# Differential attention with hash-routed expert feed-forward gate on normalised tokens

A Trainium2 kernel in Tile, and a series of changes to it. Each change is traced through the code, then its result is given.

The kernel normalises 8 batches of 512 tokens, projects them to queries, keys and values, and stages the queries and keys as bfloat16 pieces through `scr_q` and `scr_k`. Routing sorts tokens by a hash of two normalised features into at most 39 slots of 128, and `expert_setup` packs each expert's weights into a record of `scr_e`. The main loop runs 16 attention groups; between their matmuls it steps the row-maximum generator, the attention output work in `fill` and the expert slots in `back`. Each slot gathers its tokens from `scr_x`, loads two adjacent expert records and stores to `scr_y`; `finish` gathers the result, gates the attention output with it and adds the input. Tiles live in tagged pools whose slots are handed out at first writes, and the waits between engines and DMAs are built from the accesses recorded in code order.

## The inputs

The reference program's inputs, by name, type and shape:

~~~text
L0_attn_hidden_states: float32 [8, 512, 128]
L0_attn_Wq: float32 [128, 128]
L0_attn_bq: float32 [128]
L0_attn_Wk: float32 [128, 128]
L0_attn_bk: float32 [128]
L0_attn_Wv: float32 [128, 128]
L0_attn_bv: float32 [128]
L0_attn_Wo: float32 [128, 128]
L0_attn_bo: float32 [128]
L0_attn_lambda_q1: float32 [16]
L0_attn_lambda_k1: float32 [16]
L0_attn_lambda_q2: float32 [16]
L0_attn_lambda_k2: float32 [16]
L0_attn_ln_w: float32 [128]
L0_attn_ln_b: float32 [128]
L0_ffn_W1: float32 [8, 128, 512]
L0_ffn_b1: float32 [8, 512]
L0_ffn_W2: float32 [8, 512, 128]
L0_ffn_b2: float32 [8, 128]
~~~

## The kernel

This version passes the check below.

~~~python
from collections import deque
from contextlib import ExitStack
import concourse.bass as bass
import concourse.tile as tile
from concourse import bass_utils, mybir
from concourse.masks import make_identity
from concourse._compat import with_exitstack
F32 = mybir.dt.float32
F16 = mybir.dt.float16
BF = mybir.dt.bfloat16
I32 = mybir.dt.int32
AF = mybir.ActivationFunctionType
ALU = mybir.AluOpType
AX = mybir.AxisListType
PSUM = bass.MemoryType.PSUM
P = 128
NB = 8
S = 512
D = 128
NH = 8
HD = 16
NJ = 4
NT = NB * NJ
E = 8
FF = 512
NFC = FF // P
EPS = 1e-5
LAMBDA_INIT = 0.8
NU = (NT * P + E * (P - 1)) // P
NUP = 40
XS = 256.0
WS = 256.0
HS = XS * WS
RW2 = FF
RB1 = RW2 + FF
RCC = RB1 + 2 * NFC
REC = RCC + D
@with_exitstack
def kernel_body(
    ctx: ExitStack,
    tc: tile.TileContext,
    x, Wq, bq, Wk, bk, Wv, bv, Wo, bo, lq1, lk1, lq2, lk2, ln_w, ln_b,
    W1, b1, W2, b2, out,
):
    nc = tc.nc
    scr_q = nc.dram_tensor("scr_q", [NB, 6, P, S], BF, kind="Internal").ap()
    scr_k = nc.dram_tensor("scr_k", [NB, 6, P, S], BF, kind="Internal").ap()
    scr_m = nc.dram_tensor("scr_m", [2 * NB, 2, 4 * NJ, P], BF, kind="Internal").ap()
    scr_s = nc.dram_tensor("scr_s", [NB, P, NJ, D], F32, kind="Internal").ap()
    scr_x = nc.dram_tensor("scr_x", [NT * P, D], F32, kind="Internal").ap()
    scr_y = nc.dram_tensor("scr_y", [NU * P, D], F32, kind="Internal").ap()
    scr_e = nc.dram_tensor("scr_e", [E + 1, P, REC], F32, kind="Internal").ap()
    cst = ctx.enter_context(tc.tile_pool(name="cst", bufs=1))
    res = ctx.enter_context(tc.tile_pool(name="res", bufs=1))
    wk2 = ctx.enter_context(tc.tile_pool(name="wk2", bufs=2))
    wk3 = ctx.enter_context(tc.tile_pool(name="wk3", bufs=3))
    epool = ctx.enter_context(tc.tile_pool(name="epool", bufs=8))
    wpool = ctx.enter_context(tc.tile_pool(name="wpool", bufs=3))
    p_sc = ctx.enter_context(tc.tile_pool(name="p_sc", bufs=2, space=PSUM))
    p_mx = ctx.enter_context(tc.tile_pool(name="p_mx", bufs=2, space=PSUM))
    p_av = ctx.enter_context(tc.tile_pool(name="p_av", bufs=1, space=PSUM))
    p_h = ctx.enter_context(tc.tile_pool(name="p_h", bufs=1, space=PSUM))
    p_m = ctx.enter_context(tc.tile_pool(name="p_m", bufs=2, space=PSUM))
    def mtile(name, shape=None, dt=F32):
        return p_m.tile(shape or [P, 512], dt, tag="m", name=name)
    def const(name, shape, dt=F32):
        return cst.tile(shape, dt, tag=name, name=name)
    xt = {}
    def load_x(b):
        xt[b] = wk3.tile([P, NJ, D], F32, tag="xin", name=f"xin{b}", bufs=4)
        nc.sync.dma_start(xt[b], x[b].rearrange("(p j) d -> p j d", j=NJ))
    load_x(0)
    wq_sb = const("wq_sb", [P, D])
    wk_sb = const("wk_sb", [P, D])
    wv_sb = const("wv_sb", [P, D])
    wo_sb = const("wo_sb", [P, D])
    nc.scalar.dma_start(wq_sb, Wq)
    nc.scalar.dma_start(wk_sb, Wk)
    qkb = const("qkb", [P, 2])
    nc.scalar.dma_start(qkb[:, 0:1], bq.rearrange("(p o) -> p o", o=1))
    nc.scalar.dma_start(qkb[:, 1:2], bk.rearrange("(p o) -> p o", o=1))
    lam_in = const("lam_in", [P, 4, HD])
    for i, l in enumerate((lq1, lk1, lq2, lk2)):
        nc.scalar.dma_start(lam_in[:, i, :], l.partition_broadcast(P))
    nc.scalar.dma_start(wv_sb, Wv)
    bv_bc = const("bv_bc", [P, D])
    nc.scalar.dma_start(bv_bc, bv.partition_broadcast(P))
    load_x(1)
    nc.sync.dma_start(wo_sb, Wo)
    lnwb = const("lnwb", [P, 2])
    nc.sync.dma_start(lnwb[:, 0:1], ln_w.rearrange("(p o) -> p o", o=1))
    nc.sync.dma_start(lnwb[:, 1:2], ln_b.rearrange("(p o) -> p o", o=1))
    bo_bc = const("bo_bc", [P, D])
    nc.sync.dma_start(bo_bc, bo.partition_broadcast(P))
    for b in range(2, 4):
        load_x(b)
    b1row = const("b1row", [E * NFC, P])
    nc.sync.dma_start(b1row, b1.rearrange("e (c p) -> (e c) p", p=P))
    ident = const("ident", [P, P])
    make_identity(nc, ident)
    ident16 = const("ident16", [P, P], BF)
    nc.vector.tensor_copy(ident16, ident)
    iota_i = const("iota_i", [P, P], I32)
    nc.gpsimd.iota(iota_i, pattern=[[1, P]], base=0, channel_multiplier=0)
    iota_f = const("iota_f", [P, P])
    nc.vector.tensor_copy(iota_f, iota_i)
    iota_b = const("iota_b", [P, P], BF)
    nc.vector.tensor_copy(iota_b, iota_i)
    pid_i = const("pid_i", [P, 1], I32)
    nc.gpsimd.iota(pid_i, pattern=[[0, 1]], base=0, channel_multiplier=1)
    pid_f = const("pid_f", [P, 1])
    nc.vector.tensor_copy(pid_f, pid_i)
    upper = const("upper", [P, P], BF)
    nc.vector.tensor_scalar(upper, iota_f, pid_f, None, op0=ALU.is_gt)
    ones16 = const("ones16", [P, P], BF)
    nc.vector.memset(ones16, 1.0)
    mhalf = const("mhalf", [P, NT])
    nc.gpsimd.memset(mhalf, -0.5)
    wqp = const("wqp", [P, HD, NH])
    wkp = const("wkp", [P, HD, NH])
    nc.vector.tensor_scalar(
        wqp, wq_sb.rearrange("p (h d) -> p d h", d=HD), 0.25, None, op0=ALU.mult
    )
    nc.vector.tensor_copy(wkp, wk_sb.rearrange("p (h d) -> p d h", d=HD))
    wqp = wqp.rearrange("p d h -> p (d h)")
    wkp = wkp.rearrange("p d h -> p (d h)")
    identp = const("identp", [P, HD, NH])
    nc.vector.tensor_copy(identp, ident.rearrange("p (h d) -> p d h", d=HD))
    pb = mtile("ps_b")
    nc.tensor.matmul(
        pb[:, :2], lhsT=identp.rearrange("p d h -> p (d h)"), rhs=qkb, start=True, stop=True
    )
    qkbp = const("qkbp", [P, 2])
    nc.vector.tensor_scalar(qkbp[:, 0:1], pb[:, 0:1], 0.25, None, op0=ALU.mult)
    nc.vector.tensor_copy(qkbp[:, 1:2], pb[:, 1:2])
    lprod = const("lprod", [P, 2, HD])
    for i in range(2):
        nc.vector.tensor_mul(lprod[:, i, :], lam_in[:, 2 * i, :], lam_in[:, 2 * i + 1, :])
    lsum = const("lsum", [P, 2])
    nc.vector.tensor_reduce(lsum, lprod, AX.X, ALU.add)
    lexp = const("lexp", [P, 2])
    nc.scalar.activation(lexp, lsum, AF.Exp)
    nlam = const("nlam", [P, 1])
    nc.vector.tensor_sub(nlam, lexp[:, 1:2], lexp[:, 0:1])
    nc.vector.tensor_scalar(nlam, nlam, LAMBDA_INIT, None, op0=ALU.subtract)
    wvm = const("wvm", [P, D // 2])
    nc.vector.scalar_tensor_tensor(
        wvm, wv_sb[:, D // 2:], nlam, wv_sb[:, :D // 2], op0=ALU.mult, op1=ALU.add
    )
    bvm = const("bvm", [P, D // 2])
    nc.vector.scalar_tensor_tensor(
        bvm, bv_bc[:, D // 2:], nlam, bv_bc[:, :D // 2], op0=ALU.mult, op1=ALU.add
    )
    NST = 3
    qst = [const(f"qst{i}", [P, NH, S], BF) for i in range(NST)]
    kst = [const(f"kst{i}", [P, NH, S], BF) for i in range(NST)]
    vag = [const(f"vag{i}", [P, NJ, 4, 32]) for i in range(NB)]
    def fixed(b):
        nc.gpsimd.memset(vag[b][:, :, :, 17:32], 0.0)
        nc.gpsimd.memset(vag[b][:, :, :, 16:17], 1.0)
    for t in kst:
        nc.vector.memset(t[96:98], 1.0)
    def rstd_of(mv, n, tag):
        ve = wk3.tile([P, n], F32, tag="ve" + tag, name="ve" + tag)
        nc.vector.tensor_scalar(ve, mv[:, :, 1], EPS, None, op0=ALU.add)
        r = wk3.tile([P, n], F32, tag="rs" + tag, name="rs" + tag)
        nc.gpsimd.tensor_tensor(r, ve, mhalf[:, :n], op=ALU.pow)
        return r
    def norm_tiles(src, dst, tag, first):
        st = wk3.tile([P, NJ, 6], F32, tag="st" + tag, name="st" + tag)
        mv = wk3.tile([P, NJ, 2], F32, tag="mv" + tag, name="mv" + tag)
        for j in range(NJ):
            nc.vector.bn_stats(st[:, j, :], src[:, j, :])
        for j in range(NJ):
            nc.vector.bn_aggr(mv[:, j, :], st[:, j, :])
        r = rstd_of(mv, NJ, tag)
        nm = wk3.tile([P, NJ], F32, tag="nm" + tag, name="nm" + tag)
        nc.vector.tensor_scalar(nm, mv[:, :, 0], -1.0, None, op0=ALU.mult)
        for j in range(NJ):
            eng = nc.vector if first else nc.gpsimd
            eng.tensor_scalar(
                dst[:, j, :], src[:, j, :], nm[:, j:j + 1], r[:, j:j + 1],
                op0=ALU.add, op1=ALU.mult,
            )
    s01 = const("s01", [P, NT])
    def layer_norm(b):
        if b + 3 < NB and b > 0:
            load_x(b + 3)
        xs = xt.pop(b)
        xn = epool.tile([P, NJ, D], F32, tag="e", name=f"xn{b}")
        norm_tiles(xs, xn, "x", b == 0)
        nc.vector.tensor_tensor(
            s01[:, b * NJ:(b + 1) * NJ], xn[:, :, 0], xn[:, :, 1], op=ALU.add
        )
        nc.sync.dma_start(
            scr_x[b * NJ * P:(b + 1) * NJ * P].rearrange("(j p) d -> p j d", p=P),
            xn,
        )
        return xn
    def prep(b, xn):
        tr = mtile(f"ps_t{b}")
        for j in range(NJ):
            nc.tensor.transpose(tr[:, j * P:(j + 1) * P], xn[:, j, :], ident)
        xT = wk2.tile([P, S], F32, tag="xT", name=f"xT{b}")
        nc.scalar.copy(xT, tr)
        yield
        for w, bi, scr in ((wqp, 0, scr_q), (wkp, 1, scr_k)):
            ps = mtile(f"ps_qk{b}_{bi}")
            nc.tensor.matmul(ps, lhsT=w, rhs=xT, start=True, stop=True)
            pl = wk2.tile([P, 3, S], BF, tag="pl", name=f"pl{b}_{bi}")
            r1 = wk2.tile([P, S], F32, tag="r1", name=f"r1{b}_{bi}")
            nc.scalar.activation(pl[:, 0, :], ps, AF.Identity, bias=qkbp[:, bi:bi + 1])
            nc.vector.scalar_tensor_tensor(
                r1, ps, qkbp[:, bi:bi + 1], pl[:, 0, :], op0=ALU.add, op1=ALU.subtract
            )
            nc.gpsimd.tensor_scalar(
                pl[:, 1, :], r1, 1.0, 0.0, op0=ALU.mult, op1=ALU.add
            )
            nc.gpsimd.tensor_tensor(pl[:, 2, :], r1, pl[:, 1, :], op=ALU.subtract)
            yield
            pick = (0, 0, 0, 1, 1, 2) if bi == 0 else (0, 1, 2, 0, 1, 0)
            sv = scr[b].rearrange("t p s -> p t s")
            if bi == 0:
                nc.sync.dma_start(sv[:, 0:3, :], pl[:, 0:1, :].to_broadcast([P, 3, S]))
                nc.sync.dma_start(sv[:, 3:5, :], pl[:, 1:2, :].to_broadcast([P, 2, S]))
                nc.sync.dma_start(sv[:, 5:6, :], pl[:, 2:3, :])
            else:
                nc.sync.dma_start(sv[:, 0:3, :], pl)
                nc.sync.dma_start(sv[:, 3:5, :], pl[:, 0:2, :])
                nc.sync.dma_start(sv[:, 5:6, :], pl[:, 0:1, :])
            yield
        pv = mtile(f"ps_v{b}")
        for j in range(NJ):
            nc.tensor.matmul(
                pv[:, j * 64:(j + 1) * 64], lhsT=xT[:, j * P:(j + 1) * P], rhs=wvm,
                start=True, stop=True,
            )
        nc.vector.tensor_tensor(
            vag[b][:, :, :, 0:HD],
            pv[:, :NJ * 64].rearrange("p (j h d) -> p j h d", j=NJ, d=HD),
            bvm.rearrange("p (h d) -> p h d", d=HD).unsqueeze(1).to_broadcast([P, NJ, 4, HD]),
            op=ALU.add,
        )
        fixed(b)
        yield
    def load_stacks(b):
        for dst, scr in ((qst, scr_q), (kst, scr_k)):
            nc.sync.dma_start(
                dst[b % NST][0:96].rearrange("p h s -> p (h s)"),
                scr[b].rearrange("t (d h) s -> (t d) (h s)", h=NH),
            )
    def rowmax(gm):
        b, g = gm // 2, gm % 2
        qs, ks = qst[b % NST], kst[b % NST]
        mx = wk2.tile([P, 4 * NJ], F32, tag="mx", name=f"mx{gm}")
        for h in range(4 * g, 4 * g + 4):
            for j in range(NJ):
                ps = p_mx.tile([P, S], F32, tag="mx", name=f"ps_mx{b}_{h}_{j}")
                nc.tensor.matmul(
                    ps, lhsT=qs[0:96, h, j * P:(j + 1) * P], rhs=ks[0:96, h, :],
                    start=True, stop=True,
                )
                i = (h % 4) * NJ + j
                nc.vector.tensor_reduce(mx[:, i:i + 1], ps, AX.X, ALU.max)
                if h % 4 == 3 and j == NJ - 1:
                    break
                yield
        nm = wk2.tile([P, 2, 4 * NJ], BF, tag="nmx", name=f"nmx{gm}")
        nc.vector.tensor_scalar(nm[:, 0, :], mx, -1.0, None, op0=ALU.mult)
        nc.vector.scalar_tensor_tensor(
            nm[:, 1, :], mx, -1.0, nm[:, 0, :], op0=ALU.mult, op1=ALU.subtract
        )
        tp = mtile(f"ps_nm{gm}", [P, P], BF)
        nc.tensor.transpose(tp[0:32, :], nm.rearrange("p r c -> p (r c)"), ident16)
        nt = wk2.tile([32, P], BF, tag="nt", name=f"nt{gm}")
        nc.vector.tensor_copy(nt, tp[0:32, :])
        nc.sync.dma_start(scr_m[gm].rearrange("r c p -> (r c) p"), nt)
        nc.sync.dma_start(
            qs[96:98, 4 * g:4 * g + 4, :].rearrange("p h s -> p (h s)"),
            scr_m[gm].rearrange("r c p -> r (c p)"),
        )
        yield
    aS = {}
    def attention(gm):
        b, g = gm // 2, gm % 2
        qs, ks, va = qst[b % NST], kst[b % NST], vag[b]
        if True:
            av = p_av.tile([P, S], F32, tag="av", name=f"ps_av{b}_{g}")
            for c in range(NJ):
                es = []
                for jh in range(4):
                    h = 4 * g + jh
                    ps = p_sc.tile([P, S], F32, tag="sc", name=f"ps_sc{b}_{h}_{c}")
                    nc.tensor.matmul(
                        ps, lhsT=ks[0:98, h, c * P:(c + 1) * P], rhs=qs[0:98, h, :],
                        start=True, stop=True,
                    )
                    e = epool.tile([P, S], F32, tag="e", name=f"e{b}_{h}_{c}")
                    nc.scalar.activation(e, ps, AF.Exp)
                    es.append(e)
                    yield
                for jh in range(4):
                    nc.tensor.matmul(
                        av[32 * jh:32 * jh + 32, :], lhsT=va[:, c, jh, :], rhs=es[jh],
                        start=(c == 0), stop=(c == NJ - 1), tile_position=(0, 32 * jh),
                    )
            avs = wk2.tile([P, S], F32, tag="avs", name=f"avs{b}_{g}")
            nc.scalar.copy(avs, av)
            fill.append(attn_out(b, g, avs))
    def attn_out(b, g, avs):
        tr = mtile(f"ps_a{b}_{g}")
        for j in range(NJ):
            nc.tensor.transpose(tr[:, j * P:(j + 1) * P], avs[:, j * P:(j + 1) * P], ident)
        tv = tr.rearrange("p (j h c) -> p j h c", j=NJ, c=32)
        rd = wk2.tile([P, NJ, 4], F32, tag="rd", name=f"rd{b}_{g}")
        nc.vector.reciprocal(rd, tv[:, :, :, HD])
        if g == 0:
            aS[b] = wk2.tile([P, NJ, D], F32, tag="aS", name=f"aS{b}")
        a = aS[b]
        nc.vector.tensor_tensor(
            a[:, :, g * 64:(g + 1) * 64].rearrange("p j (h d) -> p j h d", d=HD),
            tv[:, :, :, 0:HD], rd.unsqueeze(3).to_broadcast([P, NJ, 4, HD]), op=ALU.mult,
        )
        yield
        if g == 0:
            return
        an = wk2.tile([P, NJ, D], F32, tag="an", name=f"an{b}")
        norm_tiles(a, an, "a", False)
        yield
        tr = mtile(f"ps_at{b}")
        for j in range(NJ):
            nc.tensor.transpose(tr[:, j * P:(j + 1) * P], an[:, j, :], ident)
        aT = wk2.tile([P, S], F32, tag="aT", name=f"aT{b}")
        nc.scalar.copy(aT, tr)
        yield
        po = mtile(f"ps_o{b}")
        for j in range(NJ):
            nc.tensor.matmul(
                po[:, j * P:(j + 1) * P], lhsT=aT[:, j * P:(j + 1) * P], rhs=wop,
                start=True, stop=True,
            )
        s_sb = wk2.tile([P, NJ, D], F32, tag="an", name=f"s{b}")
        nc.vector.tensor_tensor(
            s_sb, po.rearrange("p (j d) -> p j d", d=D),
            bop.unsqueeze(1).to_broadcast([P, NJ, D]), op=ALU.add,
        )
        nc.sync.dma_start(scr_s[b], s_sb)
        yield
    osc = 0.5 * (1.0 - LAMBDA_INIT)
    wop = const("wop", [P, D])
    bop = const("bop", [P, D])
    def out_proj_setup():
        nc.vector.tensor_scalar(
            wop, wo_sb, lnwb[:, 0:1], osc, op0=ALU.mult, op1=ALU.mult
        )
        lb = const("lb", [P, P])
        nc.vector.tensor_scalar(
            lb, lnwb[:, 1:2].to_broadcast([P, P]), osc, None, op0=ALU.mult
        )
        ps = mtile("ps_bo")
        nc.tensor.matmul(ps[:, :D], lhsT=lb, rhs=wo_sb, start=True, stop=True)
        nc.vector.scalar_tensor_tensor(
            bop, bo_bc, 0.5, ps[:, :D], op0=ALU.mult, op1=ALU.add
        )
    nb1 = const("nb1", [P, E, NFC])
    def expert_setup():
        ps = mtile("ps_b1")
        nc.tensor.transpose(ps[:, :E * NFC], b1row, ident[:E * NFC, :E * NFC])
        nc.vector.tensor_scalar(
            nb1.rearrange("p e c -> p (e c)"), ps[:, :E * NFC], -HS, None, op0=ALU.mult
        )
        yield
        for e in range(E):
            w1 = wk2.tile([P, FF], F32, tag="f", name=f"w1in{e}")
            w2 = wk2.tile([P, NFC, D], F32, tag="th", name=f"w2in{e}")
            b2e = wk2.tile([P, 2, D], F32, tag="b2e", name=f"b2e{e}")
            nc.sync.dma_start(w1, W1[e])
            nc.sync.dma_start(w2, W2[e].rearrange("(c p) d -> p c d", p=P))
            nc.sync.dma_start(b2e[:, 0, :], b2[e].partition_broadcast(P))
            nc.sync.dma_start(b2e[:, 1, :], b2[(e + 1) % E].partition_broadcast(P))
            rec = wpool.tile([P, REC], F32, tag="w", name=f"rec{e}")
            hl = rec[:, :RW2].bitcast(F16)
            hi, lo = hl[:, 0:FF], hl[:, FF:2 * FF]
            w2s = rec[:, RW2:RB1]
            nc.scalar.activation(hi, w1, AF.Copy, scale=WS)
            nc.vector.scalar_tensor_tensor(
                lo, w1, WS, hi, op0=ALU.mult, op1=ALU.subtract
            )
            nc.gpsimd.tensor_scalar(
                w2s, w2.rearrange("p c d -> p (c d)"), 0.5 / HS, 0.0,
                op0=ALU.mult, op1=ALU.add,
            )
            nc.vector.tensor_copy(rec[:, RB1:RB1 + NFC], nb1[:, e, :])
            nc.vector.tensor_scalar(
                rec[:, RB1 + NFC:RCC], nb1[:, e, :], -1.0, None, op0=ALU.mult
            )
            nb = wk2.tile([P, NFC, P], F32, tag="aS", name=f"nb{e}")
            nc.scalar.copy(nb, nb1[:, e, :].unsqueeze(2).to_broadcast([P, NFC, P]))
            ps = mtile(f"ps_c{e}")
            for c in range(NFC):
                nc.tensor.matmul(
                    ps[:, :D], lhsT=nb[:, c, :],
                    rhs=w2s[:, c * D:(c + 1) * D],
                    start=(c == 0), stop=(c == NFC - 1),
                )
            nc.vector.tensor_tensor(
                b2e[:, 0, :], b2e[:, 0, :], b2e[:, 1, :], op=ALU.add
            )
            nc.vector.scalar_tensor_tensor(
                rec[:, RCC:], b2e[:, 0, :], 0.5, ps[:, :D], op0=ALU.mult, op1=ALU.subtract
            )
            nc.sync.dma_start(scr_e[e], rec)
            if e == 0:
                nc.sync.dma_start(scr_e[E], rec)
            yield
    inv_i = const("inv_i", [P, NUP], I32)
    pos_i = const("pos_i", [P, NT], I32)
    grp_i = const("grp_i", [P, NUP], I32)
    def floor_nonneg(src, n, tag):
        ti = const("fi" + tag, [P, n], I32)
        nc.vector.tensor_copy(ti, src)
        tf = const("ff" + tag, [P, n])
        nc.vector.tensor_copy(tf, ti)
        gt = const("fg" + tag, [P, n])
        nc.vector.tensor_tensor(gt, tf, src, op=ALU.is_gt)
        nc.vector.tensor_sub(tf, tf, gt)
        return tf
    def routing():
        sg = const("sg", [P, NT])
        nc.vector.tensor_scalar(sg, s01, 0.0, None, op0=ALU.is_ge)
        nc.vector.tensor_scalar(sg, sg, 2.0, -1.0, op0=ALU.mult, op1=ALU.add)
        ab = const("ab", [P, NT])
        nc.vector.tensor_mul(ab, s01, sg)
        fl = floor_nonneg(ab, NT, "s")
        nc.vector.tensor_mul(fl, fl, sg)
        nc.vector.tensor_scalar(fl, fl, 32.0, None, op0=ALU.add)
        h8 = const("h8", [P, NT])
        nc.vector.tensor_scalar(h8, fl, 0.125, None, op0=ALU.mult)
        f8 = floor_nonneg(h8, NT, "h")
        hm = const("hm", [P, NT])
        nc.vector.scalar_tensor_tensor(hm, f8, -8.0, fl, op0=ALU.mult, op1=ALU.add)
        oh = const("oh", [P, E, NT])
        oh16 = const("oh16", [P, E, NT], BF)
        for g in range(E):
            nc.vector.tensor_scalar(oh[:, g, :], hm, float(g), None, op0=ALU.is_equal)
        nc.vector.tensor_copy(oh16, oh)
        yield
        rank = mtile("ps_rank")
        tot = mtile("ps_tot")
        ohf = oh16.rearrange("p g t -> p (g t)")
        nc.tensor.matmul(rank[:, :E * NT], lhsT=upper, rhs=ohf, start=True, stop=True)
        nc.tensor.matmul(tot[:, :E * NT], lhsT=ones16, rhs=ohf, start=True, stop=True)
        tots = const("tots", [P, E, NT])
        nc.vector.tensor_copy(tots.rearrange("p g t -> p (g t)"), tot[:, :E * NT])
        keep = const("keep", [P, E, NT])
        nc.vector.memset(keep, 1.0)
        nc.vector.memset(keep[:, :, 0:1], 0.0)
        cum = const("cum", [P, E, NT])
        nc.vector.tensor_tensor_scan(
            cum.rearrange("p g t -> p (g t)"), keep.rearrange("p g t -> p (g t)"),
            tots.rearrange("p g t -> p (g t)"), 0.0, op0=ALU.mult, op1=ALU.add,
        )
        tl = const("tl", [P, E])
        nc.vector.tensor_scalar(
            tl, cum[:, :, NT - 1], float(P - 1), 1.0 / P, op0=ALU.add, op1=ALU.mult
        )
        nt = floor_nonneg(tl, E, "t")
        end = const("end", [P, E])
        nc.vector.tensor_tensor_scan(
            end, keep[:, 0, 1:2].to_broadcast([P, E]), nt, 0.0, op0=ALU.mult, op1=ALU.add
        )
        beg = const("beg", [P, E])
        nc.vector.tensor_sub(beg, end, nt)
        nc.vector.tensor_scalar(beg, beg, float(P), None, op0=ALU.mult)
        at = const("at", [P, E, NT])
        nc.vector.tensor_sub(at, cum, tots)
        nc.vector.tensor_tensor(
            at, at, rank[:, :E * NT].rearrange("p (g t) -> p g t", t=NT), op=ALU.add
        )
        nc.vector.tensor_tensor(
            at, at, beg.unsqueeze(2).to_broadcast([P, E, NT]), op=ALU.add
        )
        nc.vector.tensor_mul(at, at, oh)
        pos = const("pos", [P, NT])
        nc.vector.tensor_reduce(pos, at.rearrange("p g t -> p t g"), AX.X, ALU.add)
        nc.vector.tensor_copy(pos_i, pos)
        pu = const("pu", [P, NT])
        nc.vector.tensor_scalar(pu, pos, 1.0 / P, None, op0=ALU.mult)
        pu = floor_nonneg(pu, NT, "u")
        pr = const("pr", [P, NT])
        nc.vector.scalar_tensor_tensor(
            pr, pu, -float(P), pos, op0=ALU.mult, op1=ALU.add
        )
        ge = const("ge", [P, NUP, E])
        nc.vector.tensor_tensor(
            ge, iota_f[:, :NUP].unsqueeze(2).to_broadcast([P, NUP, E]),
            end.unsqueeze(1).to_broadcast([P, NUP, E]), op=ALU.is_ge,
        )
        gs = const("gs", [P, NUP])
        nc.vector.tensor_reduce(gs, ge, AX.X, ALU.add)
        nc.vector.tensor_scalar(gs, gs, float(E - 1), None, op0=ALU.min)
        nc.vector.tensor_copy(grp_i, gs)
        yield
        ps = mtile("ps_inv")
        beq = wk2.tile([P, NT, NUP], BF, tag="r1", name="beq")
        nc.vector.tensor_tensor(
            beq, iota_b[:, :NUP].unsqueeze(1).to_broadcast([P, NT, NUP]),
            pu.unsqueeze(2).to_broadcast([P, NT, NUP]), op=ALU.is_equal,
        )
        bb = wk2.tile([P, NT, 2, NUP], BF, tag="pl2", name="bb", bufs=1)
        nc.vector.tensor_tensor(
            bb[:, :, 0, :], beq, iota_b[:, :NT].unsqueeze(2).to_broadcast([P, NT, NUP]),
            op=ALU.mult,
        )
        nc.vector.tensor_scalar(bb[:, :, 1, :], beq, pid_f, None, op0=ALU.mult)
        yield
        for t in range(NT):
            A = wk3.tile([P, P], BF, tag="A", name=f"A{t}")
            nc.vector.tensor_scalar(A, iota_b, pr[:, t:t + 1], None, op0=ALU.is_equal)
            nc.tensor.matmul(
                ps[:, :2 * NUP], lhsT=A, rhs=bb[:, t].rearrange("p r u -> p (r u)"),
                start=(t == 0), stop=(t == NT - 1),
            )
            if t % 8 == 7:
                yield
        iv = const("iv", [P, 2, NUP])
        nc.vector.tensor_copy(iv.rearrange("p r u -> p (r u)"), ps[:, :2 * NUP])
        ivf = const("ivf", [P, NUP])
        nc.vector.scalar_tensor_tensor(
            ivf, iv[:, 0, :], float(P), iv[:, 1, :], op0=ALU.mult, op1=ALU.add
        )
        nc.vector.tensor_copy(inv_i, ivf)
        yield
    slots = {}
    def slot_load(u):
        xg = wk3.tile([P, D], F32, tag="xg", name=f"xg{u}", bufs=4)
        nc.gpsimd.indirect_dma_start(
            out=xg, out_offset=None, in_=scr_x,
            in_offset=bass.IndirectOffsetOnAxis(ap=inv_i[:, u:u + 1], axis=0),
        )
        w = wpool.tile([P, 2, REC], F32, tag="w", name=f"w{u}")
        r = nc.sync.value_load(grp_i[0:1, u:u + 1], min_val=0, max_val=E - 1)
        nc.sync.dma_start(
            w, scr_e[bass.ds(r, 2)].rearrange("e p f -> p e f")
        )
        slots[u] = (xg, w)
    def slot(u):
        if u == 0:
            slot_load(0)
            slot_load(1)
        if u + 2 < NU:
            slot_load(u + 2)
        xg, w = slots.pop(u)
        tr = mtile(f"ps_x{u}")
        nc.tensor.transpose(tr[:, :P], xg, ident)
        xf = wk2.tile([P, P], F32, tag="xf", name=f"xf{u}")
        nc.scalar.activation(xf, tr[:, :P], AF.Copy, scale=XS)
        xh = wk2.tile([P, 2, P], F16, tag="xh", name=f"xh{u}")
        nc.gpsimd.tensor_scalar(xh[:, 0, :], xf, 1.0, 0.0, op0=ALU.mult, op1=ALU.add)
        nc.gpsimd.tensor_tensor(xh[:, 1, :], xf, xh[:, 0, :], op=ALU.subtract)
        yield
        hid = []
        w1 = w[:, :, :RW2].bitcast(F16)
        for e in range(2):
            ph = p_h.tile([P, FF], F32, tag="h", name=f"ps_h{u}_{e}")
            for c in range(NFC):
                for n, (wi, xi) in enumerate(((0, 0), (0, 1), (1, 0))):
                    nc.tensor.matmul(
                        ph[:, c * P:(c + 1) * P],
                        lhsT=w1[:, e, wi * FF + c * P:wi * FF + (c + 1) * P],
                        rhs=xh[:, xi, :], start=(n == 0), stop=(n == 2),
                    )
                if c == 1:
                    yield
            hd = wk2.tile([P, NFC, P], F32, tag="hd", name=f"hd{u}_{e}", bufs=3)
            if e == 0:
                nbs = w[:, 0, RB1:RB1 + NFC]
                nc.vector.tensor_tensor(
                    hd, ph.rearrange("p (c t) -> p c t", t=P),
                    nbs.unsqueeze(2).to_broadcast([P, NFC, P]), op=ALU.max,
                )
            else:
                for c in range(NFC):
                    nc.scalar.activation(
                        hd[:, c, :], ph[:, c * P:(c + 1) * P], AF.Relu,
                        bias=w[:, 1, RB1 + NFC + c:RB1 + NFC + c + 1],
                    )
            hid.append(hd)
            yield
        py = mtile(f"ps_y{u}")
        for e in range(2):
            w2s = w[:, e, RW2:RB1]
            for c in range(NFC):
                nc.tensor.matmul(
                    py[:, :D], lhsT=hid[e][:, c, :], rhs=w2s[:, c * D:(c + 1) * D],
                    start=(e == 0 and c == 0), stop=(e == 1 and c == NFC - 1),
                )
                if c == 1:
                    yield
            if e == 0:
                yield
        ys = wk3.tile([P, D], F32, tag="ys", name=f"ys{u}")
        nc.scalar.copy(ys, py[:, :D])
        nc.gpsimd.tensor_tensor(ys, ys, w[:, 0, RCC:], op=ALU.add)
        nc.sync.dma_start(scr_y[u * P:(u + 1) * P], ys)
        yield
    def finish(b):
        f = wk2.tile([P, NJ, D], F32, tag="f", name=f"f{b}")
        for j in range(NJ):
            t = b * NJ + j
            nc.gpsimd.indirect_dma_start(
                out=f[:, j, :], out_offset=None, in_=scr_y,
                in_offset=bass.IndirectOffsetOnAxis(ap=pos_i[:, t:t + 1], axis=0),
            )
        xs = wk3.tile([P, NJ, D], F32, tag="xin", name=f"xo{b}", bufs=4)
        nc.sync.dma_start(xs, x[b].rearrange("(p j) d -> p j d", j=NJ))
        sb = wk2.tile([P, NJ, D], F32, tag="aS", name=f"sb{b}")
        nc.sync.dma_start(sb, scr_s[b])
        th = wk2.tile([P, NJ, D], F32, tag="th", name=f"th{b}")
        nc.scalar.activation(th, f, AF.Tanh, scale=0.5)
        nc.vector.scalar_tensor_tensor(th, th, 1.0, f, op0=ALU.add, op1=ALU.mult)
        yield
        nc.gpsimd.tensor_tensor(th, th, sb, op=ALU.mult)
        nc.vector.tensor_tensor(xs, th, xs, op=ALU.add)
        nc.sync.dma_start(out[b].rearrange("(p j) d -> p j d", j=NJ), xs)
        yield
    fill = deque()
    back = deque()
    def take(q):
        while q:
            try:
                next(q[0])
                return True
            except StopIteration:
                q.popleft()
        return False
    def drain(gen):
        for _ in gen:
            pass
    drain(prep(0, layer_norm(0)))
    load_stacks(0)
    xns = {b: layer_norm(b) for b in range(1, NB)}
    drain(rowmax(0))
    for b in range(1, NB):
        drain(prep(b, xns[b]))
        if b < 2:
            load_stacks(b)
    out_proj_setup()
    drain(routing())
    drain(rowmax(1))
    drain(expert_setup())
    for u in range(NU):
        back.append(slot(u))
    per = 16
    total = 2 * NB * per
    n_back = NU * 9
    done = 0
    for gm in range(2 * NB):
        if gm % 2 == 0 and gm // 2 + 2 < NB:
            load_stacks(gm // 2 + 2)
        mxg = rowmax(gm + 2) if gm + 2 < 2 * NB else iter(())
        step = 0
        for _ in attention(gm):
            next(mxg, None)
            take(fill)
            step += 1
            want = (gm * per + step) * n_back // (total - 32)
            while done < want and take(back):
                done += 1
        drain(mxg)
    while take(back):
        pass
    while take(fill):
        pass
    fin = [finish(b) for b in range(NB)]
    for f in fin:
        drain(f)
_INS = ['L0_attn_hidden_states', 'L0_attn_Wq', 'L0_attn_bq', 'L0_attn_Wk', 'L0_attn_bk',
        'L0_attn_Wv', 'L0_attn_bv', 'L0_attn_Wo', 'L0_attn_bo', 'L0_attn_lambda_q1',
        'L0_attn_lambda_k1', 'L0_attn_lambda_q2', 'L0_attn_lambda_k2', 'L0_attn_ln_w',
        'L0_attn_ln_b', 'L0_ffn_W1', 'L0_ffn_b1', 'L0_ffn_W2', 'L0_ffn_b2']
_OUTS = [((8, 512, 128), 'float32')]
def kernel(**inputs):
    import numpy as _np
    import concourse.bacc as _bacc
    import concourse.tile as _tile
    from concourse import mybir as _mybir
    from concourse.bass_utils import run_bass_kernel_spmd as _run
    nc = _bacc.Bacc("TRN2", target_bir_lowering=False, num_devices=1)
    arrays, args = {}, []
    for name in _INS:
        a = _np.ascontiguousarray(inputs[name])
        if a.dtype.kind in "iu":
            a = a.astype(_np.int64)
        arrays[f"in_{name}_dram"] = a
        args.append(nc.dram_tensor(f"in_{name}_dram", a.shape, _mybir.dt.from_np(a.dtype), kind="ExternalInput").ap())
    for i, (shape, dtype) in enumerate(_OUTS):
        dt = _mybir.dt.from_np(_np.dtype(dtype))
        args.append(nc.dram_tensor(f"out_{i}_dram", shape, dt, kind="ExternalOutput").ap())
    with _tile.TileContext(nc, schedule_with_timeline_sim=True) as tc:
        kernel_body(tc, *args)
    r = _run(nc, [arrays], core_ids=[0])
    got = tuple(r.results[0][f"out_{i}_dram"] for i in range(len(_OUTS)))
    return got[0]
~~~

## The check

Each version is built for the chip and then run in the instruction-level simulator with its race detector on. The run must end, and the outputs must be finite and agree with the reference within bounds. A version can fail by a data race (a PSUM bank conflict among them), a semaphore race, a deadlock, NaN or inf, wrong values, a read of memory that it has not written, or a refusal by the build. The simulator fills memory that was never written with NaN and refuses most reads of bytes that still belong to an earlier tile. Tile gives a tile its slot at its first write; tiles of one tag take their slots in the order in which the code first writes them, while other ready work may be reordered; a deadlock over slots is found when the kernel is built.

## Change 1, to the kernel above

~~~diff
--- before.py
+++ after.py
@@ -383,7 +383,7 @@
             hi, lo = hl[:, 0:FF], hl[:, FF:2 * FF]
             w2s = rec[:, RW2:RB1]
             nc.scalar.activation(hi, w1, AF.Copy, scale=WS)
-            nc.vector.scalar_tensor_tensor(
+            nc.gpsimd.scalar_tensor_tensor(
                 lo, w1, WS, hi, op0=ALU.mult, op1=ALU.subtract
             )
             nc.gpsimd.tensor_scalar(
@@ -697,7 +697,7 @@
     for i, (shape, dtype) in enumerate(_OUTS):
         dt = _mybir.dt.from_np(_np.dtype(dtype))
         args.append(nc.dram_tensor(f"out_{i}_dram", shape, dt, kind="ExternalOutput").ap())
-    with _tile.TileContext(nc, schedule_with_timeline_sim=True) as tc:
+    with _tile.TileContext(nc) as tc:
         kernel_body(tc, *args)
     r = _run(nc, [arrays], core_ids=[0])
     got = tuple(r.results[0][f"out_{i}_dram"] for i in range(len(_OUTS)))
~~~

The change moves the computation of `lo` in `expert_setup` from the Vector engine to GpSimd, and drops `schedule_with_timeline_sim=True` from the `TileContext`. Two things are to be checked: whether `nc.gpsimd.scalar_tensor_tensor` writes into `lo` the same float16 remainder of `w1` times `WS` minus `hi`, and whether tiles sharing tag `"w"` still get and release their slots without a deadlock under the default schedule.

`hi` is written on the Scalar engine from `w1` times `WS`. The changed line then asks GpSimd for `w1` times `WS` minus `hi` in one `scalar_tensor_tensor`: one scalar, two tensors, two ALU operations. That form is an instruction of the Vector engine alone; the Trainium skill's page "VectorE: DVE Perf Modes" names it among that engine's two-input instructions. The kernel's own lines otherwise give GpSimd `tensor_tensor`, `tensor_scalar`, `memset`, `iota` and indirect DMA. The arithmetic of the line is right, but the engine named has no instruction for it.

Tag `"w"` has three slots, filled by `rec0` to `rec7` and then `w0` to `w38`. `rec3` follows `rec0`, last read by its `scr_e` stores; `w3` follows `w0`, last read by the `ys` add near the end of `slot(0)`. Each earlier tile's readers stand before the next first write, so these slots close no circle.

`drain(expert_setup())` reaches the changed line with `e` equal to 0, and the build refuses the program there.

Verdict: the build refuses it.

Result: the version was refused by the build.

~~~text
ValueError: I-1012: Engine Pool is invalid for TensorScalarPtr instruction. Must be DVE. A scalar_tensor_tensor runs only on the Vector engine (DVE), and the compiler refuses the program. Use nc.vector.scalar_tensor_tensor
  line 701, in kernel: kernel_body(tc, *args)
  line 651, in kernel_body: drain(expert_setup())
  line 638, in drain: for _ in gen:
  line 386, in expert_setup: nc.gpsimd.scalar_tensor_tensor(
~~~

## Change 2, to the kernel above

~~~diff
--- before.py
+++ after.py
@@ -187,7 +187,7 @@
         if b + 3 < NB and b > 0:
             load_x(b + 3)
         xs = xt.pop(b)
-        xn = epool.tile([P, NJ, D], F32, tag="e", name=f"xn{b}")
+        xn = wk3.tile([P, NJ, D], F32, tag="xn", name=f"xn{b}")
         norm_tiles(xs, xn, "x", b == 0)
         nc.vector.tensor_tensor(
             s01[:, b * NJ:(b + 1) * NJ], xn[:, :, 0], xn[:, :, 1], op=ALU.add
@@ -197,14 +197,20 @@
             xn,
         )
         return xn
-    def prep(b, xn):
+    def prep(b, xn=None):
+        if xn is None:
+            xn = wk3.tile([P, NJ, D], F32, tag="xn", name=f"xp{b}")
+            nc.sync.dma_start(
+                xn, scr_x[b * NJ * P:(b + 1) * NJ * P].rearrange("(j p) d -> p j d", p=P)
+            )
+            yield
         tr = mtile(f"ps_t{b}")
         for j in range(NJ):
             nc.tensor.transpose(tr[:, j * P:(j + 1) * P], xn[:, j, :], ident)
         xT = wk2.tile([P, S], F32, tag="xT", name=f"xT{b}")
         nc.scalar.copy(xT, tr)
         yield
-        for w, bi, scr in ((wqp, 0, scr_q), (wkp, 1, scr_k)):
+        for w, bi, dst, scr in ((wqp, 0, qst, scr_q), (wkp, 1, kst, scr_k)):
             ps = mtile(f"ps_qk{b}_{bi}")
             nc.tensor.matmul(ps, lhsT=w, rhs=xT, start=True, stop=True)
             pl = wk2.tile([P, 3, S], BF, tag="pl", name=f"pl{b}_{bi}")
~~~

The change moves `xn` from `epool` to a three-slot tag `"xn"` in `wk3`, and gives `prep` an optional reload from `scr_x` and an extra loop variable `dst`. Two things are to be checked: whether `layer_norm(4)` and later calls can get an `"xn"` slot although `prep` is written after them, and whether every `prep` call still receives its `xn` and writes the right `scr`.

`xn0` is read by `prep(0, layer_norm(0))`, so `xn1`, `xn2` and `xn3` come to fill the three slots. `xn4` needs the slot of `xn1`, whose last readers are the transposes in `prep(1)`, later in the code. Tiles of one tag take their slots in the order in which the code first writes them, while other ready work may be reordered. Those transposes need `xn1`, `ident` and a tag `"m"` bank; no `layer_norm` takes an `"m"` tile, and `rowmax(0)`, which stands between, reads only batch 0. They are ready work and go ahead of the waiting writes of `xn4`. `prep(1)` thus frees a slot for `xn4`, `prep(2)` for `xn5`, `prep(3)` for `xn6`, and `prep(4)`, whose input exists by then, for `xn7`. No circle closes.

Both callers, `prep(0, layer_norm(0))` and `prep(b, xns[b])`, pass a tile, so the reload never runs. The tuples still pair `wqp`, 0, `scr_q` and `wkp`, 1, `scr_k`; `dst` is bound and unread. The slots add 3 x 2 KiB per partition to pools that sum to 196.1 of about 208 KiB, which fits.

Verdict: it passes the check.

Result: the version passed the check.

## Change 3, to the kernel above

This one passes the check and is taken as given; some later changes start from it.

~~~diff
--- before.py
+++ after.py
@@ -697,7 +697,7 @@
     for i, (shape, dtype) in enumerate(_OUTS):
         dt = _mybir.dt.from_np(_np.dtype(dtype))
         args.append(nc.dram_tensor(f"out_{i}_dram", shape, dt, kind="ExternalOutput").ap())
-    with _tile.TileContext(nc, schedule_with_timeline_sim=True) as tc:
+    with _tile.TileContext(nc) as tc:
         kernel_body(tc, *args)
     r = _run(nc, [arrays], core_ids=[0])
     got = tuple(r.results[0][f"out_{i}_dram"] for i in range(len(_OUTS)))
~~~

## Change 4, on top of change 3

~~~diff
--- before.py
+++ after.py
@@ -378,7 +378,7 @@
             nc.sync.dma_start(w2, W2[e].rearrange("(c p) d -> p c d", p=P))
             nc.sync.dma_start(b2e[:, 0, :], b2[e].partition_broadcast(P))
             nc.sync.dma_start(b2e[:, 1, :], b2[(e + 1) % E].partition_broadcast(P))
-            rec = wpool.tile([P, REC], F32, tag="w", name=f"rec{e}")
+            rec = wk2.tile([P, REC], F32, tag="rec", name=f"rec{e}")
             hl = rec[:, :RW2].bitcast(F16)
             hi, lo = hl[:, 0:FF], hl[:, FF:2 * FF]
             w2s = rec[:, RW2:RB1]
~~~

The change takes `rec` out of `wpool`'s tag `"w"` and gives it its own two-slot tag `"rec"` in `wk2`. Two things are to be checked: whether the load of `w` in `slot_load`, indexed by `bass.ds(r, 2)`, waits for every `scr_e` write without the shared slots, and whether SBUF holds the two added `rec` slots beside the unchanged three of `wpool`.

`expert_setup` stores `rec` to `scr_e[e]` eight times and to `scr_e[E]` once, nine rows in all. `drain(expert_setup())` stands before the first `slot` is stepped, so all nine stores are recorded before any load. `r` comes from `value_load` with bounds 0 and `E - 1`, and `bass.ds(r, 2)` takes two rows, so the load's range is rows 0 to 8, the whole of `scr_e`. It is a read after each of the nine writes and waits on their completion. The shared slots tied `w0` to `w2` only to `rec5`, `rec6` and `rec7`; the read-after-write dependence covers every row without them.

A `rec` takes `REC` x 4 = 1160 x 4 = 4640 bytes per partition, and two take 9.1 KiB. Without them the pools hold 84.5 (`cst`), 54.9 (`wk2`), 13.6 (`wk3`), 16 (`epool`) and 27.2 KiB (`wpool`), 196.1 of about 208. The sum becomes 205.2, which fits. `rec{e}` reuses the slot of `rec{e-2}`, whose matmuls and stores all precede it.

Verdict: it passes the check.

Result: the version passed the check.

## Change 5, on top of change 2

~~~diff
--- before.py
+++ after.py
@@ -187,7 +187,7 @@
         if b + 3 < NB and b > 0:
             load_x(b + 3)
         xs = xt.pop(b)
-        xn = wk3.tile([P, NJ, D], F32, tag="xn", name=f"xn{b}")
+        xn = wk3.tile([P, NJ, D], F32, tag="xn", name=f"xn{b}", bufs=NB)
         norm_tiles(xs, xn, "x", b == 0)
         nc.vector.tensor_tensor(
             s01[:, b * NJ:(b + 1) * NJ], xn[:, :, 0], xn[:, :, 1], op=ALU.add
@@ -210,7 +210,7 @@
         xT = wk2.tile([P, S], F32, tag="xT", name=f"xT{b}")
         nc.scalar.copy(xT, tr)
         yield
-        for w, bi, dst, scr in ((wqp, 0, qst, scr_q), (wkp, 1, kst, scr_k)):
+        for w, bi, scr in ((wqp, 0, scr_q), (wkp, 1, scr_k)):
             ps = mtile(f"ps_qk{b}_{bi}")
             nc.tensor.matmul(ps, lhsT=w, rhs=xT, start=True, stop=True)
             pl = wk2.tile([P, 3, S], BF, tag="pl", name=f"pl{b}_{bi}")
@@ -384,12 +384,12 @@
             nc.sync.dma_start(w2, W2[e].rearrange("(c p) d -> p c d", p=P))
             nc.sync.dma_start(b2e[:, 0, :], b2[e].partition_broadcast(P))
             nc.sync.dma_start(b2e[:, 1, :], b2[(e + 1) % E].partition_broadcast(P))
-            rec = wpool.tile([P, REC], F32, tag="w", name=f"rec{e}")
+            rec = wk2.tile([P, REC], F32, tag="rec", name=f"rec{e}")
             hl = rec[:, :RW2].bitcast(F16)
             hi, lo = hl[:, 0:FF], hl[:, FF:2 * FF]
             w2s = rec[:, RW2:RB1]
             nc.scalar.activation(hi, w1, AF.Copy, scale=WS)
-            nc.vector.scalar_tensor_tensor(
+            nc.gpsimd.scalar_tensor_tensor(
                 lo, w1, WS, hi, op0=ALU.mult, op1=ALU.subtract
             )
             nc.gpsimd.tensor_scalar(
@@ -400,12 +400,10 @@
             nc.vector.tensor_scalar(
                 rec[:, RB1 + NFC:RCC], nb1[:, e, :], -1.0, None, op0=ALU.mult
             )
-            nb = wk2.tile([P, NFC, P], F32, tag="aS", name=f"nb{e}")
-            nc.scalar.copy(nb, nb1[:, e, :].unsqueeze(2).to_broadcast([P, NFC, P]))
             ps = mtile(f"ps_c{e}")
             for c in range(NFC):
                 nc.tensor.matmul(
-                    ps[:, :D], lhsT=nb[:, c, :],
+                    ps[:, :D], lhsT=nb1[:, e, c:c + 1].to_broadcast([P, P]),
                     rhs=w2s[:, c * D:(c + 1) * D],
                     start=(c == 0), stop=(c == NFC - 1),
                 )
@@ -560,10 +558,12 @@
         tr = mtile(f"ps_x{u}")
         nc.tensor.transpose(tr[:, :P], xg, ident)
         xf = wk2.tile([P, P], F32, tag="xf", name=f"xf{u}")
-        nc.scalar.activation(xf, tr[:, :P], AF.Copy, scale=XS)
+        nc.scalar.copy(xf, tr[:, :P])
         xh = wk2.tile([P, 2, P], F16, tag="xh", name=f"xh{u}")
-        nc.gpsimd.tensor_scalar(xh[:, 0, :], xf, 1.0, 0.0, op0=ALU.mult, op1=ALU.add)
-        nc.gpsimd.tensor_tensor(xh[:, 1, :], xf, xh[:, 0, :], op=ALU.subtract)
+        nc.gpsimd.tensor_scalar(xh[:, 0, :], xf, XS, 0.0, op0=ALU.mult, op1=ALU.add)
+        nc.gpsimd.scalar_tensor_tensor(
+            xh[:, 1, :], xf, XS, xh[:, 0, :], op0=ALU.mult, op1=ALU.subtract
+        )
         yield
         hid = []
         w1 = w[:, :, :RW2].bitcast(F16)
@@ -703,7 +703,7 @@
     for i, (shape, dtype) in enumerate(_OUTS):
         dt = _mybir.dt.from_np(_np.dtype(dtype))
         args.append(nc.dram_tensor(f"out_{i}_dram", shape, dt, kind="ExternalOutput").ap())
-    with _tile.TileContext(nc, schedule_with_timeline_sim=True) as tc:
+    with _tile.TileContext(nc) as tc:
         kernel_body(tc, *args)
     r = _run(nc, [arrays], core_ids=[0])
     got = tuple(r.results[0][f"out_{i}_dram"] for i in range(len(_OUTS)))
~~~

The change gives `xn` `NB` slots and `rec` its own tag, replaces `nb` by a broadcast of `nb1`, moves `lo` to GpSimd, applies `XS` while forming `xh`, and drops the timeline scheduler. Two things are to be checked: whether SBUF holds the added `"xn"` and `"rec"` slots, and whether the zero-step `lhsT` from `nb1` gives `ps` the same sums as `nb`.

`xn` now takes 8 x 2 KiB and `rec` adds 2 x 4640 bytes, 9.1 KiB, to `wk2`; dropping `nb` frees nothing, because `aS` and `sb` keep tag `"aS"`. `cst` 84.5, `wk2` 63.9, `wk3` 29.6 and `epool` 16 make 194.0 of about 208 KiB, so 14 remain where `wpool` needs 27.2. This is a fault, but a pool's size is known only after the body's last `tile` call, so it is met second.

`nb1[:, e, c:c + 1].to_broadcast([P, P])` names the value `nb1[k, e, c]` for all 128 columns, as `nb[:, c, :]` held it. The sums in `ps` agree.

The deciding line forms `lo`: `scalar_tensor_tensor` is an instruction of the Vector engine alone, and here GpSimd is asked for it. `drain(expert_setup())` issues it with `e` equal to 0 while the body is still being traced. The same call for `xh[:, 1, :]` in `slot` comes later. The build stops at `lo`.

Verdict: the build refuses it.

Result: the version was refused by the build.

~~~text
ValueError: I-1012: Engine Pool is invalid for TensorScalarPtr instruction. Must be DVE. A scalar_tensor_tensor runs only on the Vector engine (DVE), and the compiler refuses the program. Use nc.vector.scalar_tensor_tensor
  line 707, in kernel: kernel_body(tc, *args)
  line 657, in kernel_body: drain(expert_setup())
  line 644, in drain: for _ in gen:
  line 392, in expert_setup: nc.gpsimd.scalar_tensor_tensor(
~~~

## Change 6, on top of change 3

~~~diff
--- before.py
+++ after.py
@@ -383,7 +383,7 @@
             hi, lo = hl[:, 0:FF], hl[:, FF:2 * FF]
             w2s = rec[:, RW2:RB1]
             nc.scalar.activation(hi, w1, AF.Copy, scale=WS)
-            nc.vector.scalar_tensor_tensor(
+            nc.gpsimd.scalar_tensor_tensor(
                 lo, w1, WS, hi, op0=ALU.mult, op1=ALU.subtract
             )
             nc.gpsimd.tensor_scalar(
@@ -554,10 +554,12 @@
         tr = mtile(f"ps_x{u}")
         nc.tensor.transpose(tr[:, :P], xg, ident)
         xf = wk2.tile([P, P], F32, tag="xf", name=f"xf{u}")
-        nc.scalar.activation(xf, tr[:, :P], AF.Copy, scale=XS)
+        nc.scalar.copy(xf, tr[:, :P])
         xh = wk2.tile([P, 2, P], F16, tag="xh", name=f"xh{u}")
-        nc.gpsimd.tensor_scalar(xh[:, 0, :], xf, 1.0, 0.0, op0=ALU.mult, op1=ALU.add)
-        nc.gpsimd.tensor_tensor(xh[:, 1, :], xf, xh[:, 0, :], op=ALU.subtract)
+        nc.gpsimd.tensor_scalar(xh[:, 0, :], xf, XS, 0.0, op0=ALU.mult, op1=ALU.add)
+        nc.gpsimd.scalar_tensor_tensor(
+            xh[:, 1, :], xf, XS, xh[:, 0, :], op0=ALU.mult, op1=ALU.subtract
+        )
         yield
         hid = []
         w1 = w[:, :, :RW2].bitcast(F16)
~~~

The change moves the computation of `lo` to GpSimd, and copies `xf` unscaled, applying `XS` in the two GpSimd instructions that form `xh`. Two things are to be checked: whether GpSimd's `scalar_tensor_tensor` gives correct float16 remainders in `lo` and `xh[:, 1, :]`, and whether `XS` enters both halves of `xh` exactly once, so that their sum is `XS` times `xf`.

Two lines now call `nc.gpsimd.scalar_tensor_tensor`: the one for `lo` in `expert_setup` and the one for `xh[:, 1, :]` in `slot`. Each combines a scalar and two tensors through `ALU.mult` and `ALU.subtract`. That instruction exists on the Vector engine only. GpSimd's other arithmetic in this kernel is `tensor_scalar`, with one tensor input, and `tensor_tensor`, with one operation; neither is this three-operand form. No float16 remainder is formed, because no instruction for it can be issued on the engine that both lines name.

The scaling itself is consistent. `xf` is a plain copy of the transposed tokens, `xh[:, 0, :]` is `xf` times `XS` rounded to float16, and `xh[:, 1, :]` is written as `xf` times `XS` minus that. `XS` enters each half once, and their sum stands for `XS` times `xf`.

`drain(expert_setup())` runs before the first `slot` is stepped, so the line for `lo`, with `e` equal to 0, is met first; the one for `xh` is a second instance of the same fault. The build refuses the program at `lo`.

Verdict: the build refuses it.

Result: the version was refused by the build.

~~~text
ValueError: I-1012: Engine Pool is invalid for TensorScalarPtr instruction. Must be DVE. A scalar_tensor_tensor runs only on the Vector engine (DVE), and the compiler refuses the program. Use nc.vector.scalar_tensor_tensor
  line 703, in kernel: kernel_body(tc, *args)
  line 653, in kernel_body: drain(expert_setup())
  line 640, in drain: for _ in gen:
  line 386, in expert_setup: nc.gpsimd.scalar_tensor_tensor(
~~~
